# A change to a kernel

A Trainium2 kernel in raw Bass. Each change is traced through the code before it is run; then its result is given, and at the end why.

## The inputs

From the reference program:

~~~python
kernel_name = 'mk_adj_resnorm_d1_adj_r2_9b4b28'
_drawn_inputs = setup_inputs
def setup_inputs(seed: int=0):
    np.random.seed(seed)
    _w = jnp.asarray
    def _rec_inputs():
        import jax
        import jax.numpy as jnp
        _gk = jax.random.key(seed)
        x = -0.0005207 + 1.001 * jax.random.normal(jax.random.fold_in(_gk, 1), (4096, 128), jnp.float32)
        _a = jax.random.bernoulli(jax.random.fold_in(_gk, 2), 0.000976562, (4096, 4096))
        _a = jnp.logical_or(_a, jnp.eye(4096, dtype=bool))
        _af = _a.astype(jnp.float32)
        _af = _af * jax.random.uniform(jax.random.fold_in(_gk, 3), (4096, 4096), jnp.float32, 0.05, 1)
        adj = _af
        return (x, adj)
    x, adj = _rec_inputs()
    def _L0_gnn_setup():
        import jax, jax.numpy as jnp
        import numpy as np
        N, IN_DIM, HID = (4096, 128, 128)
        def _gcn_layer(x, adj, W, b):
            d_inv_sqrt = (jnp.sum(adj, axis=1) + 1e-09) ** (-0.5)
            msg = d_inv_sqrt[:, None] * adj * d_inv_sqrt[None, :] @ x
            return jax.nn.relu(msg @ W + b)
        key = jax.random.key(seed)
        ks = jax.random.split(key, 9)
        feature_x = jax.random.normal(ks[0], (N, IN_DIM), dtype=jnp.float32)
        spatial_x = jax.random.normal(ks[1], (N, IN_DIM), dtype=jnp.float32)
        adj = jax.random.uniform(ks[2], (N, N), dtype=jnp.float32)
        s_in = 1.0 / np.sqrt(IN_DIM)
        s_hid = 1.0 / np.sqrt(2 * HID)
        W_f = jax.random.uniform(ks[3], (IN_DIM, HID), dtype=jnp.float32, minval=-s_in, maxval=s_in)
        b_f = jax.random.uniform(ks[4], (HID,), dtype=jnp.float32, minval=-s_in, maxval=s_in)
        W_s = jax.random.uniform(ks[5], (IN_DIM, HID), dtype=jnp.float32, minval=-s_in, maxval=s_in)
        b_s = jax.random.uniform(ks[6], (HID,), dtype=jnp.float32, minval=-s_in, maxval=s_in)
        W_att = jax.random.uniform(ks[7], (2 * HID, 1), dtype=jnp.float32, minval=-s_hid, maxval=s_hid)
        b_att = jax.random.uniform(ks[8], (1,), dtype=jnp.float32, minval=-s_hid, maxval=s_hid)
        return {'feature_x': feature_x, 'spatial_x': spatial_x, 'adj': adj, 'W_f': W_f, 'b_f': b_f, 'W_s': W_s, 'b_s': b_s, 'W_att': W_att, 'b_att': b_att}
    _L0_gnn_all = _L0_gnn_setup()
    _L0_gnn_in = {k: v for k, v in _L0_gnn_all.items() if k in ('spatial_x', 'W_f', 'b_f', 'W_s', 'b_s', 'W_att', 'b_att')}
    del _L0_gnn_all
    return {'x': x, 'adj': adj, 'L0_gnn_spatial_x': _L0_gnn_in['spatial_x'], 'L0_gnn_W_f': _L0_gnn_in['W_f'], 'L0_gnn_b_f': _L0_gnn_in['b_f'], 'L0_gnn_W_s': _L0_gnn_in['W_s'], 'L0_gnn_b_s': _L0_gnn_in['b_s'], 'L0_gnn_W_att': _L0_gnn_in['W_att'], 'L0_gnn_b_att': _L0_gnn_in['b_att']}
def setup_inputs(seed=0):
    import zlib
    import numpy as np
    out = dict(_drawn_inputs(seed))
    spreads = {}
    factors = {'L0_gnn_b_f': 3.271, 'L0_gnn_b_s': 2.998, 'L0_gnn_W_att': 5.685}
    for name, (base, spread) in spreads.items():
        noise = np.random.default_rng([zlib.crc32(name.encode()), seed]).standard_normal(out[name].shape)
        drawn = base * np.exp(spread * noise) if base else spread * noise
        out[name] = jnp.asarray(drawn.astype(out[name].dtype))
    for name, factor in factors.items():
        out[name] = (out[name] * factor).astype(out[name].dtype)
    return out
~~~

## The kernel

This version passes the check below. Lines that stand in the diff are not repeated here, as marked.

~~~python
from contextlib import ExitStack
import concourse.bass as bass
from concourse import mybir
ALU = mybir.AluOpType
ACT = mybir.ActivationFunctionType
AX = mybir.AxisListType
F32 = mybir.dt.float32
F32R = mybir.dt.float32r
P = 128
IB = 512
GT = 4
RAWS = 3
# ... lines 13 to 25 stand in the diff
    H = W_f.shape[1]
    H2 = 2 * H
# ... lines 28 to 60 stand in the diff
    watt_v = W_att.rearrange("h a -> a h").to_broadcast([P, H2])
    batt_v = b_att.rearrange("(a h) -> a h", a=1).to_broadcast([P, 1])
    with ExitStack() as ctx:
        def sb(name, shape, dt=F32):
            return ctx.enter_context(nc.sbuf_tensor(name, shape, dt))
        def ps(name, shape, dt=F32):
            return ctx.enter_context(nc.psum_tensor(name, shape, dt))
        def sem(name):
            return ctx.enter_context(nc.semaphore(name))
        raw = sb("raw", [P, RAWS, BLK])
        nat = sb("nat", [P, NATS, N // 2])
        Ah = sb("Ah", [P, SPLITS, BLK], F32R)
        Al = sb("Al", [P, SPLITS, BLK], F32R)
        acc = sb("acc", [P, G, 2, IB])
        Yh = sb("Yh", [P, YRING, H2], F32R)
# ... lines 76 to 81 stand in the diff
        epsc = sb("epsc", [P, 1])
        Wfs = sb("Wfs", [P, H2])
# ... lines 84 to 103 stand in the diff
        Yl_ok = sem("Yl_ok")
        high_ok = sem("high_ok")
        low_ok = sem("low_ok")
        early_done = sem("early_done")
        half_done = sem("half_done")
        evac_ok = sem("evac_ok")
        w_ok = sem("w_ok")
        z_ok = sem("z_ok")
        relu_ok = sem("relu_ok")
        dif_ok = sem("dif_ok")
# ... lines 114 to 207 stand in the diff
                mm = pe.matmul(to, Yh[:, t % YRING, hs], low, start=False, stop=last)
# ... lines 209 to 250 stand in the diff
                if k >= SPLITS:
                    item_done(dve, k - SPLITS)
                for a, b in pieces(k):
                    raw_here(dve, k, a)
                    dve.wait_ge(high_ok, GT * k + b)
# ... lines 256 to 261 stand in the diff
                if r >= YRING:
                    item_done(dve, 8 * (r // GT - 1) - 1)
                dve.scalar_tensor_tensor(out=Yl[:, r % YRING, :], in0=xs[:, r, :], scalar=D[:, r:r + 1],
# ... lines 265 to 329 stand in the diff
                if k >= SPLITS:
                    item_done(act, k - SPLITS)
                for a, b in pieces(k):
# ... lines 333 to 422 stand in the diff
    from concourse.bass_utils import run_bass_kernel_spmd
# ... lines 424 to 435 stand in the diff
    args.append(nc.dram_tensor("out", inputs["x"].shape, F32, kind="ExternalOutput").ap())
    build(nc, *args)
    return run_bass_kernel_spmd(nc, [arrays], core_ids=[0]).results[0]["out"]
~~~

## The check

Each version is built for the chip and then run in the instruction-level simulator with its race detector on. The run must end, and the outputs must be finite and agree with the reference within bounds. A version can fail by a data race, a semaphore race, a deadlock, NaN or inf, wrong values, a read of memory that it has not written, or a refusal by the build. The simulator fills memory that was never written with NaN and refuses most reads of bytes that still belong to an earlier tile. The race detector takes semaphore waits and drains, with what follows from them, as order. Queue order serves between TensorE's matmuls and transposes, except in the row-tile case below; on another engine it does not order a compute instruction's write after an earlier compute instruction's read, whatever the distance. It also counts as data races, when nothing orders them, two engines on one PSUM bank and 32-partition quadrant, reads included; two matmuls from different row tiles of one tiling mode into one bank and quadrant; and two Pool instructions in which different Q7 cores both read or both write the same 16 partitions, the cores being counted from each operand's start partition. A wait on an engine's compute instruction covers its earlier compute instructions. Most reads of SBUF or PSUM bytes last written under another tensor's name are refused, padding included.

## Change 1, to the kernel above

~~~diff
--- before.py
+++ after.py
@@ -13,13 +13,36 @@
 SPLITS = 3
 NATS = 3
 YRING = 8
-ROWS = 6
+ROWS = 10
 def plan(T):
     G = T // GT
-    items = [[(g, t) for g in range(4)] for t in range(GT)]
-    items += [[(g, t) for t in range(GT)] for g in range(4, G)]
-    items += [[(g, s * GT + t) for t in range(GT)] for s in range(1, G) for g in range(G)]
-    return items
+    runs, items = [], []
+    def spread(gs, tiles):
+        new = [len(runs) + i for i in range(len(gs))]
+        runs.extend((g, tiles, i) for i, g in enumerate(gs))
+        items.extend([(e, t) for e in new] for t in tiles)
+    def column(gs, tiles):
+        new = [len(runs) + i for i in range(len(gs))]
+        runs.extend((g, tiles, i % 4) for i, g in enumerate(gs))
+        blocks = [(e, t) for e in new for t in tiles]
+        items.extend(blocks[i:i + 4] for i in range(0, len(blocks), 4))
+    low_gs, high_gs = list(range(4)), list(range(4, G))
+    for tiles in ([0, 1], [2, 3]):
+        spread(low_gs, tiles)
+        column(high_gs, tiles)
+    for s in range(1, G - 2):
+        tiles = list(range(s * GT, (s + 1) * GT))
+        if s <= 2:
+            spread(low_gs, tiles)
+            column(high_gs, tiles)
+        else:
+            column(low_gs + high_gs, tiles)
+    first = len(runs)
+    s6, s7 = list(range((G - 2) * GT, (G - 1) * GT)), list(range((G - 1) * GT, T))
+    runs.extend((g, s6 + s7, g % 3) for g in range(G))
+    order = [(0, s6), (1, s6), (0, s7), (1, s7)] + [(g, s) for g in range(2, G) for s in (s6, s7)]
+    items.extend([(first + g, t) for t in s] for g, s in order)
+    return runs, items
 def build(nc, At, adj, xs_in, W_f, W_s, b_f, b_s, W_att, b_att, out):
     N = adj.shape[0]
     F = W_f.shape[0]
@@ -28,33 +51,71 @@
     T = N // P
     G = T // GT
     assert F == P and H == P and T % GT == 0 and G == 8
-    items = plan(T)
+    runs, items = plan(T)
     K = len(items)
+    FINAL = K - 2 * G
+    FIRST_LAST = len(runs) - G
     BLK = GT * IB
-    def sum_of(k):
-        return 3 if k < 4 else k
-    def item_of(e):
-        return 3 if e < 4 else e
-    FINAL = K - G
-    def pair(e):
-        return e % 4 if e < FINAL else (e - FINAL) % 3
-    def before_in_pair(e):
-        return max((d for d in range(max(0, e - 4), e) if pair(d) == pair(e)), default=None)
-    def halves_at(k):
-        if k < 7:
-            return [(k + 1, 0), (k + 1, 1)]
-        n = 16 + (k - 7)
-        return [(n // 2, n % 2)] if n < 2 * T else []
-    def y_before(k):
-        rows = [r for r in range(1, T) if (r - 1 if r < 8 else 9 + 2 * (r - 8)) == k - 1]
-        return ([0] if k == 0 else []) + rows
-    NL = T
+    assert K == T * G // GT
+    def sweeps(k):
+        order, i = [], 0
+        while i < GT:
+            n = i
+            while n < GT and items[k][n][0] == items[k][i][0]:
+                n += 1
+            order += [(j, half) for half in range(2) for j in range(i, n)]
+            i = n
+        return order
+    done_no, last_signal, end_item = {}, {}, {}
+    for k in range(K):
+        for j, half in sweeps(k):
+            e, t = items[k][j]
+            if t == runs[e][1][-1]:
+                done_no[e, half] = len(done_no) + 1
+                last_signal[k] = ("half", len(done_no))
+                end_item[e] = k
+        j, half = sweeps(k)[-1]
+        e, t = items[k][j]
+        if t != runs[e][1][-1]:
+            last_signal[k] = ("early", 1 + sum(s == "early" for s, n in last_signal.values()))
+    evac_order = sorted(range(len(runs)), key=lambda e: done_no[e, 0])
+    evac_no = {e: i for i, e in enumerate(evac_order)}
+    ends = [end_item[FIRST_LAST + g] for g in range(G)]
+    def same_pair_before(e):
+        return max((evac_no[d] for d in range(e) if runs[d][2] == runs[e][2]), default=None)
+    def same_group_before(e):
+        return max((evac_no[d] for d in range(e) if runs[d][0] == runs[e][0]), default=None)
+    STEADY = 12
+    halves = {k: [] for k in range(K)}
+    for k, r in [(0, 0), (1, 1), (4, 2), (5, 3), (8, 4), (9, 5), (10, 6), (11, 7)]:
+        halves[k] = [(r, 0), (r, 1)]
+    n, k = 16, STEADY
+    while n < 2 * T:
+        for _ in range(2 if (k - STEADY) % 3 == 0 else 1):
+            if n < 2 * T:
+                halves[k].append((n // 2, n % 2))
+                n += 1
+        k += 1
+    def y_position(r):
+        whole = next(k for k in range(K) if (r, 1) in halves[k])
+        s = r // GT
+        if s < 2:
+            return whole
+        free = (s - 1) * G + 2 + (r % GT if s < G - 1 else 0)
+        return max(whole, free)
+    y_at = {k: [] for k in range(K)}
+    for r in range(T):
+        y_at[y_position(r)].append(r)
     H_F, H_S, H_ALL = slice(0, H), slice(H, H2), slice(0, H2)
-    Y_OUT, XS = slice(H2, H2 + F), slice(H2 + F, H2 + 2 * F)
-    L_GATE, L_Y, L_NORM = 1, 3, 5
+    Y_OUT = slice(H2, H2 + F)
+    L_MIX, L_JOIN, L_NORM = 4, 6, 7
+    TAIL = G - 1
+    def group_at(k, lag):
+        return next((g for g in range(G) if FINAL + (ends[g] - FINAL) + lag == k), None)
     At_v = At.rearrange("(k p c) -> k p c", p=P, c=BLK)
     adj_v = adj.rearrange("(r p) (h c) -> r h p c", p=P, h=2)
-    xs_v = xs_in.rearrange("(m t p) f -> m p t f", t=GT, p=P)
+    adj_q = adj.rearrange("(r p) (q c) -> r q p c", p=P, q=4)
+    xs_v = xs_in.rearrange("(m p t f) -> m p t f", p=P, t=GT, f=H2)
     out_v = out.rearrange("(r p) f -> r p f", p=P)
     bf_v = b_f.rearrange("(a h) -> a h", a=1).to_broadcast([P, H])
     bs_v = b_s.rearrange("(a h) -> a h", a=1).to_broadcast([P, H])
@@ -76,6 +137,7 @@
         Yl = sb("Yl", [P, YRING, H2], F32R)
         xs = sb("xs", [P, T, H2])
         rs = sb("rs", [P, T, 2])
+        rs0 = sb("rs0", [P, 6])
         dg = sb("dg", [P, T])
         D = sb("D", [P, T])
         mhalf = sb("mhalf", [P, 1])
@@ -84,20 +146,25 @@
         bias = sb("bias", [P, H2])
         watt = sb("watt", [P, H2])
         batt = sb("batt", [P, 1])
-        fin = sb("fin", [P, ROWS, 2 * H2])
+        fin = sb("fin", [P, ROWS, H2 + F])
         junk = sb("junk", [P, 2, H2])
+        dead = sb("dead", [P, H2])
         lg = sb("lg", [P, ROWS, 2])
         st6 = sb("st6", [P, 6])
-        mv = sb("mv", [P, ROWS, 4])
+        mv = sb("mv", [P, ROWS, 5])
         sums = ps("sums", [P, 4, 2, IB])
         raw_in = [sem(f"raw_in{i}") for i in range(RAWS)]
         raw0_in = [sem(f"raw0_in{i}") for i in range(GT)]
+        raw1_in = [sem(f"raw1_in{i}") for i in range(GT)]
         nat_in = [sem(f"nat_in{i}") for i in range(NATS)]
-        xs_sem = [sem(f"xs_in{i}") for i in range(2)]
+        nat0_in = [sem(f"nat0_in{i}") for i in range(4)]
+        x_first = sem("x_first")
+        xs_sem = [sem(f"xs_in{i}") for i in range(G)]
         const_in = sem("const_in")
         pool_const = sem("pool_const")
         rs_act = sem("rs_act")
         rs_dve = sem("rs_dve")
+        part_ok = sem("part_ok")
         dg_ok = sem("dg_ok")
         D_ok = sem("D_ok")
         Yh_ok = sem("Yh_ok")
@@ -114,94 +181,96 @@
         res_ok = sem("res_ok")
         hw_ok = sem("hw_ok")
         logit_ok = sem("logit_ok")
+        dlogit_ok = sem("dlogit_ok")
         gate_ok = sem("gate_ok")
         y_ok = sem("y_ok")
         stats_ok = sem("stats_ok")
         aggr_ok = sem("aggr_ok")
         vare_ok = sem("vare_ok")
         rstd_ok = sem("rstd_ok")
+        shift_ok = sem("shift_ok")
         norm_ok = sem("norm_ok")
         stored = sem("stored")
         block = ctx.enter_context(nc.Block())
         def item_done(eng, k):
-            if k < 3:
-                eng.wait_ge(early_done, k + 1)
-            else:
-                eng.wait_ge(half_done, 2 * (sum_of(k) + 1))
+            which, n = last_signal[k]
+            eng.wait_ge(half_done if which == "half" else early_done, n)
         def raw_here(eng, k, piece):
             if k == 0:
                 eng.wait_ge(raw0_in[piece], 16)
-            elif k % RAWS == 0:
-                eng.wait_ge(raw_in[0], 16 * (k // RAWS))
+            elif k == 1:
+                eng.wait_ge(raw1_in[piece], 16)
             else:
-                eng.wait_ge(raw_in[k % RAWS], 16 * (k // RAWS + 1))
+                slot = k % RAWS
+                before = 1 if slot < 2 else 0
+                eng.wait_ge(raw_in[slot], 16 * (k // RAWS + 1 - before))
         def pieces(k):
-            return [(i, i + 1) for i in range(GT)] if k == 0 else [(0, GT)]
+            return [(i, i + 1) for i in range(GT)] if k < 2 else [(0, GT)]
         def nat_here(eng, n):
-            eng.wait_ge(nat_in[n % NATS], 16 * (n // NATS + 1))
-        def nat_summed(eng, n):
-            if n == 1:
-                eng.wait_ge(rs_dve, 1)
+            slot = n % NATS
+            before = 1 if slot < 2 else 0
+            eng.wait_ge(nat_in[slot], 16 * (n // NATS + 1 - before))
+        def rows_summed(eng, n):
+            if n < 2:
+                eng.wait_ge(rs_act, 1 + n)
+                eng.wait_ge(rs_dve, 1 + n)
             else:
-                eng.wait_ge(rs_act, n if n > 1 else 1)
-        def rows_summed(eng, r):
-            eng.wait_ge(rs_act, 1 if r == 0 else 2 * r + 1)
-            if r == 0:
-                eng.wait_ge(rs_dve, 1)
-        rows_of = [(FINAL + u // GT, (items[FINAL + u // GT][0][0]) * GT + u % GT) for u in range(T)]
+                eng.wait_ge(rs_act, n + 1)
         @block.sync
         def _(sp):
             def load_item(k):
                 if k >= RAWS:
                     sp.wait_ge(low_ok, GT * (k - RAWS + 1))
-                if k == 0:
+                if k < 2:
                     for i in range(GT):
-                        sp.dma_start(raw[:, 0, i * IB:(i + 1) * IB],
-                                     At_v[0, :, i * IB:(i + 1) * IB]).then_inc(raw0_in[i], 16)
+                        sp.dma_start(raw[:, k, i * IB:(i + 1) * IB],
+                                     At_v[k, :, i * IB:(i + 1) * IB]).then_inc((raw0_in, raw1_in)[k][i], 16)
                 else:
                     sp.dma_start(raw[:, k % RAWS, :], At_v[k]).then_inc(raw_in[k % RAWS], 16)
             def load_half(r, h):
                 n = 2 * r + h
+                if r == 0:
+                    for q in (2 * h, 2 * h + 1):
+                        sp.dma_start(nat[:, h, (q % 2) * (N // 4):(q % 2 + 1) * (N // 4)],
+                                     adj_q[0, q]).then_inc(nat0_in[q], 16)
+                    return
                 if n >= NATS:
-                    nat_summed(sp, n - NATS)
+                    rows_summed(sp, n - NATS)
                 sp.dma_start(nat[:, n % NATS, :], adj_v[r, h]).then_inc(nat_in[n % NATS], 16)
             def load_x(m):
-                if m >= 2:
-                    sp.wait_ge(xs_sem[m % 2], 16 * (m // 2))
-                sp.dma_start(xs[:, m * GT:(m + 1) * GT, :], xs_v[m]).then_inc(xs_sem[m % 2], 16)
-            load_half(0, 0)
-            load_half(0, 1)
-            load_x(0)
+                sp.dma_start(xs[:, m * GT:(m + 1) * GT, :], xs_v[m]).then_inc(xs_sem[m], 16)
             for k in range(K):
+                for r, h in halves[k]:
+                    load_half(r, h)
+                if k == 0:
+                    sp.dma_start(xs[:, 0:1, :], xs_v[0, :, 0:1, :]).then_inc(x_first, 16)
+                if k == 1:
+                    sp.dma_start(xs[:, 1:GT, :], xs_v[0, :, 1:GT, :]).then_inc(xs_sem[0], 16)
                 load_item(k)
-                for r, h in halves_at(k):
-                    load_half(r, h)
-                if k == 2:
+                if k == 6:
                     load_x(1)
-                if k == 5:
+                if k % G == 3 and k > G and k // G + 1 < G:
+                    load_x(k // G + 1)
+                if k == 3 * G:
                     sp.dma_start(Wfs[:, 0:H], W_f).then_inc(const_in, 16)
                     sp.dma_start(Wfs[:, H:H2], W_s).then_inc(const_in, 16)
                     sp.dma_start(bias[:, 0:H], bf_v).then_inc(const_in, 16)
                     sp.dma_start(bias[:, H:H2], bs_v).then_inc(const_in, 16)
                     sp.dma_start(watt[:, :], watt_v).then_inc(const_in, 16)
                     sp.dma_start(batt[:, :], batt_v).then_inc(const_in, 16)
-                if k % G == 4 and k > G and k // G + 1 < G:
-                    load_x(k // G + 1)
-            for u in range(T):
-                r = rows_of[u][1]
-                sp.wait_ge(norm_ok, u + 1)
+            for r in range(T):
+                sp.wait_ge(norm_ok, r + 1)
                 sp.dma_start(out_v[r], xs[:, r, 0:F]).then_inc(stored, 16)
             sp.wait_ge(stored, 16 * T)
         @block.tensor
         def _(pe):
-            def block_of(k, i, half):
-                g, t = items[k][i]
-                e = sum_of(k) if k >= 4 else g
-                first = i == 0 if k >= 4 else k == 0
-                last = i == GT - 1 if k >= 4 else k == 3
-                to = sums[:, pair(e), half, :]
+            def block_of(k, j, half):
+                e, t = items[k][j]
+                g, tiles, pair = runs[e]
+                first, last = t == tiles[0], t == tiles[-1]
+                to = sums[:, pair, half, :]
                 hs = slice(half * H, (half + 1) * H)
-                cols = slice(i * IB, (i + 1) * IB)
+                cols = slice(j * IB, (j + 1) * IB)
                 high, low = Ah[:, k % SPLITS, cols], Al[:, k % SPLITS, cols]
                 pe.matmul(to, Yh[:, t % YRING, hs], high, start=first, stop=False)
                 pe.matmul(to, Yl[:, t % YRING, hs], high, start=False, stop=False)
@@ -209,42 +278,38 @@
                 if last:
                     mm.then_inc(half_done, 1)
                 return mm
-            def weigh(u):
-                k, r = rows_of[u]
-                g = r // GT
-                if u % GT == 0:
-                    pe.wait_ge(evac_ok, 2 * (k + 1))
-                if u >= 2:
-                    pe.wait_ge(z_ok, u - 1)
-                cols = slice((r % GT) * P, (r % GT + 1) * P)
-                for half in range(2):
-                    mm = pe.matmul(sums[:, 3, u % 2, half * H:(half + 1) * H], acc[:, g, half, cols],
-                                   Wfs[:, half * H:(half + 1) * H], start=True, stop=True)
-                mm.then_inc(w_ok, 1)
+            def weigh(g):
+                pe.wait_ge(evac_ok, 2 * (evac_no[FIRST_LAST + g] + 1))
+                if g >= 1:
+                    pe.wait_ge(z_ok, GT * g)
+                for q in range(GT):
+                    for half in range(2):
+                        mm = pe.matmul(sums[:, 3, q // 2, (q % 2) * H2 + half * H:(q % 2) * H2 + (half + 1) * H],
+                                       acc[:, g, half, q * P:(q + 1) * P],
+                                       Wfs[:, half * H:(half + 1) * H], start=True, stop=True)
+                    mm.then_inc(w_ok, 1)
+            started = set()
             for k in range(K):
-                pe.wait_ge(Yl_ok, max(t for g, t in items[k]) + 1)
-                if k >= 4:
-                    old = before_in_pair(k)
-                    pe.wait_ge(evac_ok, 2 * (old + 1))
+                pe.wait_ge(Yl_ok, max(t for e, t in items[k]) + 1)
                 if k == FINAL:
                     pe.wait_ge(const_in, 16 * 6)
-                if k < 4:
-                    for i in range(GT):
-                        pe.wait_ge(low_ok, GT * k + i + 1)
-                        for half in range(2):
-                            mm = block_of(k, i, half)
-                    if k < 3:
-                        mm.then_inc(early_done, 1)
-                else:
+                if k >= 2:
                     pe.wait_ge(low_ok, GT * (k + 1))
-                    for half in range(2):
-                        for i in range(GT):
-                            block_of(k, i, half)
-                if k > FINAL:
-                    for u in range((k - 1 - FINAL) * GT, (k - FINAL) * GT):
-                        weigh(u)
-            for u in range(T - GT, T):
-                weigh(u)
+                for j, half in sweeps(k):
+                    if k < 2 and half == 0:
+                        pe.wait_ge(low_ok, GT * k + j + 1)
+                    e = items[k][j][0]
+                    if e not in started:
+                        started.add(e)
+                        if same_pair_before(e) is not None:
+                            pe.wait_ge(evac_ok, 2 * (same_pair_before(e) + 1))
+                    mm = block_of(k, j, half)
+                if last_signal[k][0] == "early":
+                    mm.then_inc(early_done, 1)
+                g = group_at(k, 1)
+                if g is not None:
+                    weigh(g)
+            weigh(TAIL)
         @block.vector
         def _(dve):
             def low(k):
@@ -256,6 +321,8 @@
                     dve.tensor_tensor(Al[:, k % SPLITS, a * IB:b * IB], raw[:, k % RAWS, a * IB:b * IB],
                                       Ah[:, k % SPLITS, a * IB:b * IB],
                                       ALU.subtract).then_inc(low_ok, b - a)
+                    if k < 2 and a == 0:
+                        y_low(k)
             def y_low(r):
                 dve.wait_ge(Yh_ok, r + 1)
                 dve.wait_ge(D_ok, r + 1)
@@ -265,65 +332,77 @@
                                          in1=Yh[:, r % YRING, :].bitcast(F32), op0=ALU.mult,
                                          op1=ALU.subtract).then_inc(Yl_ok, 1)
             def evacuate(e):
-                g = items[item_of(e)][e if e < 4 else 0][0]
+                g, tiles, pair = runs[e]
                 for half in range(2):
-                    dve.wait_ge(half_done, 2 * e + half + 1)
-                    if e < G:
-                        dve.tensor_copy(acc[:, g, half, :], sums[:, pair(e), half, :]).then_inc(evac_ok, 1)
+                    dve.wait_ge(half_done, done_no[e, half])
+                    if same_group_before(e) is None:
+                        dve.tensor_copy(acc[:, g, half, :], sums[:, pair, half, :]).then_inc(evac_ok, 1)
                     else:
-                        dve.wait_ge(evac_ok, 2 * (e - G) + half + 1)
-                        dve.tensor_tensor(acc[:, g, half, :], sums[:, pair(e), half, :], acc[:, g, half, :],
+                        dve.wait_ge(evac_ok, 2 * same_group_before(e) + half + 1)
+                        dve.tensor_tensor(acc[:, g, half, :], sums[:, pair, half, :], acc[:, g, half, :],
                                           ALU.add).then_inc(evac_ok, 1)
-            def affine(u):
-                r = rows_of[u][1]
-                dve.wait_ge(w_ok, u + 1)
-                if u == 0:
+            def affine(r):
+                q = r % GT
+                dve.wait_ge(w_ok, r + 1)
+                if r == 0:
                     dve.wait_ge(const_in, 16 * 6)
-                if u >= ROWS:
-                    dve.wait_ge(norm_ok, u - ROWS + 1)
-                dve.scalar_tensor_tensor(out=fin[:, u % ROWS, H_ALL], in0=sums[:, 3, u % 2, 0:H2],
+                if r >= ROWS:
+                    dve.wait_ge(norm_ok, r - ROWS + 1)
+                dve.scalar_tensor_tensor(out=fin[:, r % ROWS, H_ALL],
+                                         in0=sums[:, 3, q // 2, (q % 2) * H2:(q % 2 + 1) * H2],
                                          scalar=D[:, r:r + 1], in1=bias[:, :], op0=ALU.mult,
                                          op1=ALU.add).then_inc(z_ok, 1)
-            def join(u):
-                f = fin[:, u % ROWS, :]
-                dve.wait_ge(gate_ok, u + 1)
-                dve.wait_ge(dif_ok, u + 1)
-                dve.wait_ge(res_ok, u + 1)
-                dve.scalar_tensor_tensor(out=f[:, Y_OUT], in0=f[:, Y_OUT], scalar=lg[:, u % ROWS, 1:2],
-                                         in1=f[:, XS], op0=ALU.mult, op1=ALU.add).then_inc(y_ok, 1)
-                dve.wait_ge(y_ok, u + 1)
-                if u >= 1:
-                    dve.wait_ge(aggr_ok, u)
+            def tail_logit(r):
+                dve.wait_ge(relu_ok, r + 1)
+                if r > T - GT:
+                    dve.wait_ge(dlogit_ok, r - (T - GT))
+                dve.scalar_tensor_tensor(out=dead[:, :], in0=fin[:, r % ROWS, H_ALL], scalar=0.0,
+                                         in1=watt[:, :], op0=ALU.add, op1=ALU.mult,
+                                         accum_out=lg[:, r % ROWS, 0:1]).then_inc(dlogit_ok, 1)
+            def join(r):
+                f = fin[:, r % ROWS, :]
+                dve.wait_ge(gate_ok, r + 1)
+                dve.wait_ge(dif_ok, r + 1)
+                dve.wait_ge(res_ok, r + 1)
+                dve.scalar_tensor_tensor(out=f[:, Y_OUT], in0=f[:, Y_OUT], scalar=lg[:, r % ROWS, 1:2],
+                                         in1=xs[:, r, 0:F], op0=ALU.mult, op1=ALU.add).then_inc(y_ok, 1)
+                dve.wait_ge(y_ok, r + 1)
+                if r >= 1:
+                    dve.wait_ge(aggr_ok, r)
                 dve.bn_stats(st6[:, :], f[:, Y_OUT]).then_inc(stats_ok, 1)
-                dve.wait_ge(stats_ok, u + 1)
-                dve.bn_aggr(mv[:, u % ROWS, 0:2], st6[:, :]).then_inc(aggr_ok, 1)
-            def normalise(u):
-                r = rows_of[u][1]
-                dve.wait_ge(rstd_ok, u + 1)
-                dve.tensor_scalar(xs[:, r, 0:F], fin[:, u % ROWS, Y_OUT], mv[:, u % ROWS, 0:1],
-                                  mv[:, u % ROWS, 3:4], ALU.subtract, ALU.mult).then_inc(norm_ok, 1)
-            def beside(slot):
-                if slot < T:
-                    affine(slot)
-                if 0 <= slot - L_Y < T:
-                    join(slot - L_Y)
-                if 0 <= slot - L_NORM < T:
-                    normalise(slot - L_NORM)
-            nat_here(dve, 1)
-            dve.tensor_reduce(rs[:, 0, 1:2], nat[:, 1, :], AX.X, ALU.add).then_inc(rs_dve, 1)
-            for k in range(K + 3):
+                dve.wait_ge(stats_ok, r + 1)
+                dve.bn_aggr(mv[:, r % ROWS, 0:2], st6[:, :]).then_inc(aggr_ok, 1)
+            def of_group(g):
+                return range(g * GT, (g + 1) * GT)
+            for q in (1, 3):
+                dve.wait_ge(nat0_in[q], 16)
+                dve.tensor_reduce(rs0[:, q:q + 1], nat[:, q // 2, N // 4:N // 2], AX.X,
+                                  ALU.add).then_inc(rs_dve, 1)
+            for k in range(K + 2):
                 if k < K:
                     low(k)
-                for r in y_before(k):
-                    y_low(r)
-                for e in range(K):
-                    if item_of(e) == k - 2:
+                    for r in y_at[k]:
+                        if r >= 2:
+                            y_low(r)
+                g = group_at(k, L_MIX)
+                if g is not None:
+                    for r in of_group(g):
+                        affine(r)
+                for e in evac_order:
+                    if end_item[e] == k - 2:
                         evacuate(e)
-                if FINAL + 3 <= k:
-                    for u in range((k - 3 - FINAL) * GT, (k - 2 - FINAL) * GT):
-                        beside(u)
-            for slot in range(T, T + L_NORM):
-                beside(slot)
+                g = group_at(k, L_JOIN)
+                if g is not None:
+                    for r in of_group(g):
+                        join(r)
+            for r in of_group(TAIL):
+                affine(r)
+                join(r - GT)
+            for r in of_group(TAIL):
+                tail_logit(r)
+                if r > T - GT:
+                    join(r - 1)
+            join(T - 1)
         @block.scalar
         def _(act):
             def high(k):
@@ -333,90 +412,126 @@
                     raw_here(act, k, a)
                     act.activation(Ah[:, k % SPLITS, a * IB:b * IB], raw[:, k % RAWS, a * IB:b * IB],
                                    ACT.Copy).then_inc(high_ok, b - a)
+                    if k < 2 and a == 0:
+                        y_high(k)
             def row_sum(r, h):
                 n = 2 * r + h
+                if r == 0:
+                    act.wait_ge(nat0_in[2 * h], 16)
+                    act.activation(nat[:, h, 0:N // 4], nat[:, h, 0:N // 4], ACT.Copy,
+                                   accum_out=rs0[:, 2 * h:2 * h + 1]).then_inc(rs_act, 1)
+                    return
                 nat_here(act, n)
                 act.activation(nat[:, n % NATS, :], nat[:, n % NATS, :], ACT.Copy,
                                accum_out=rs[:, r, h:h + 1]).then_inc(rs_act, 1)
             def y_high(r):
-                m = r // GT
                 act.wait_ge(D_ok, r + 1)
-                act.wait_ge(xs_sem[m % 2], 16 * (m // 2 + 1))
+                if r == 0:
+                    act.wait_ge(x_first, 16)
+                else:
+                    act.wait_ge(xs_sem[r // GT], 16)
                 if r >= YRING:
                     item_done(act, 8 * (r // GT - 1) - 1)
                 act.activation(Yh[:, r % YRING, :], xs[:, r, :], ACT.Copy,
                                scale=D[:, r:r + 1]).then_inc(Yh_ok, 1)
-            def relu(u):
-                act.wait_ge(z_ok, u + 1)
-                act.activation(fin[:, u % ROWS, H_ALL], fin[:, u % ROWS, H_ALL], ACT.Relu).then_inc(relu_ok, 1)
-            def gate(u):
-                act.wait_ge(hw_ok, u + 1)
-                if u >= 2:
-                    act.wait_ge(logit_ok, u - 1)
-                act.activation(junk[:, u % 2, :], fin[:, u % ROWS, H_ALL], ACT.Copy,
-                               accum_out=lg[:, u % ROWS, 0:1]).then_inc(logit_ok, 1)
-                act.wait_ge(logit_ok, u + 1)
-                act.activation(lg[:, u % ROWS, 1:2], lg[:, u % ROWS, 0:1], ACT.Sigmoid,
+            def relu(r):
+                act.wait_ge(z_ok, r + 1)
+                act.activation(fin[:, r % ROWS, H_ALL], fin[:, r % ROWS, H_ALL], ACT.Relu).then_inc(relu_ok, 1)
+            def gate(r):
+                if r < T - GT:
+                    act.wait_ge(hw_ok, r + 1)
+                    if r >= 2:
+                        act.wait_ge(logit_ok, r - 1)
+                    act.activation(junk[:, r % 2, :], fin[:, r % ROWS, H_ALL], ACT.Copy,
+                                   accum_out=lg[:, r % ROWS, 0:1]).then_inc(logit_ok, 1)
+                    act.wait_ge(logit_ok, r + 1)
+                else:
+                    act.wait_ge(dlogit_ok, r - (T - GT) + 1)
+                act.activation(lg[:, r % ROWS, 1:2], lg[:, r % ROWS, 0:1], ACT.Sigmoid,
                                bias=batt[:, :]).then_inc(gate_ok, 1)
-            def beside(slot):
-                if slot < T:
-                    relu(slot)
-                if 0 <= slot - L_GATE < T:
-                    gate(slot - L_GATE)
-            row_sum(0, 0)
-            for k in range(K + 3):
-                if k == 0:
-                    high(0)
-                    y_high(0)
-                elif k < K:
+            def normalise(r):
+                act.wait_ge(shift_ok, r + 1)
+                act.activation(xs[:, r, 0:F], fin[:, r % ROWS, Y_OUT], ACT.Identity,
+                               bias=mv[:, r % ROWS, 4:5], scale=mv[:, r % ROWS, 3:4]).then_inc(norm_ok, 1)
+            def of_group(g):
+                return range(g * GT, (g + 1) * GT)
+            for k in range(K + 2):
+                if k < K:
+                    for r, h in halves[k]:
+                        row_sum(r, h)
                     high(k)
-                    for r in y_before(k):
-                        y_high(r)
-                if k < K:
-                    for r, h in halves_at(k):
-                        row_sum(r, h)
+                    for r in y_at[k]:
+                        if r >= 2:
+                            y_high(r)
                 if k == FINAL:
                     act.wait_ge(const_in, 16 * 6)
-                if FINAL + 3 <= k:
-                    for u in range((k - 3 - FINAL) * GT, (k - 2 - FINAL) * GT):
-                        beside(u)
-            for slot in range(T, T + L_GATE):
-                beside(slot)
+                g = group_at(k, L_NORM)
+                if g is not None:
+                    for r in of_group(g):
+                        normalise(r)
+                g = group_at(k, L_JOIN - 1)
+                if g is not None:
+                    for r in of_group(g):
+                        gate(r)
+                g = group_at(k, L_MIX)
+                if g is not None:
+                    for r in of_group(g):
+                        relu(r)
+            for r in of_group(TAIL):
+                gate(r - GT)
+                relu(r)
+            for r in of_group(TAIL):
+                normalise(r - GT)
+                gate(r)
+            for r in of_group(TAIL):
+                normalise(r)
         @block.gpsimd
         def _(pool):
             def degree(r):
-                rows_summed(pool, r)
+                rows_summed(pool, 2 * r + 1)
                 pool.tensor_scalar(dg[:, r:r + 1], rs[:, r, 0:1], rs[:, r, 1:2], 1e-9,
                                    ALU.add, ALU.add).then_inc(dg_ok, 1)
                 pool.wait_ge(dg_ok, r + 1)
                 pool.tensor_tensor(D[:, r:r + 1], dg[:, r:r + 1], mhalf[:, :], ALU.pow).then_inc(D_ok, 1)
-            def mix(u):
-                r = rows_of[u][1]
-                f = fin[:, u % ROWS, :]
-                pool.wait_ge(relu_ok, u + 1)
+            def degree_of_first():
+                rows_summed(pool, 0)
+                pool.tensor_scalar(rs0[:, 4:5], rs0[:, 0:1], rs0[:, 1:2], 1e-9,
+                                   ALU.add, ALU.add).then_inc(part_ok, 1)
+                rows_summed(pool, 1)
+                pool.wait_ge(part_ok, 1)
+                pool.tensor_scalar(dg[:, 0:1], rs0[:, 2:3], rs0[:, 3:4], rs0[:, 4:5],
+                                   ALU.add, ALU.add).then_inc(dg_ok, 1)
+                pool.wait_ge(dg_ok, 1)
+                pool.tensor_tensor(D[:, 0:1], dg[:, 0:1], mhalf[:, :], ALU.pow).then_inc(D_ok, 1)
+            def mix(r):
+                f = fin[:, r % ROWS, :]
+                pool.wait_ge(relu_ok, r + 1)
                 pool.tensor_tensor(f[:, Y_OUT], f[:, H_F], f[:, H_S], ALU.subtract).then_inc(dif_ok, 1)
-                pool.tensor_tensor(f[:, XS], xs[:, r, 0:F], f[:, H_S], ALU.add).then_inc(res_ok, 1)
-                pool.wait_ge(dif_ok, u + 1)
-                pool.wait_ge(res_ok, u + 1)
-                pool.tensor_tensor(f[:, H_ALL], f[:, H_ALL], watt[:, :], ALU.mult).then_inc(hw_ok, 1)
-            def deviation(u):
-                pool.wait_ge(aggr_ok, u + 1)
-                pool.tensor_tensor(mv[:, u % ROWS, 2:3], mv[:, u % ROWS, 1:2], epsc[:, :],
-                                   ALU.add).then_inc(vare_ok, 1)
-                pool.wait_ge(vare_ok, u + 1)
-                pool.tensor_tensor(mv[:, u % ROWS, 3:4], mv[:, u % ROWS, 2:3], mhalf[:, :],
-                                   ALU.pow).then_inc(rstd_ok, 1)
+                pool.tensor_tensor(xs[:, r, 0:F], xs[:, r, 0:F], f[:, H_S], ALU.add).then_inc(res_ok, 1)
+                if r < T - GT:
+                    pool.wait_ge(dif_ok, r + 1)
+                    pool.wait_ge(res_ok, r + 1)
+                    pool.tensor_tensor(f[:, H_ALL], f[:, H_ALL], watt[:, :], ALU.mult).then_inc(hw_ok, 1)
+            def deviation(r):
+                m = mv[:, r % ROWS, :]
+                pool.wait_ge(aggr_ok, r + 1)
+                pool.tensor_tensor(m[:, 2:3], m[:, 1:2], epsc[:, :], ALU.add).then_inc(vare_ok, 1)
+                pool.wait_ge(vare_ok, r + 1)
+                pool.tensor_tensor(m[:, 3:4], m[:, 2:3], mhalf[:, :], ALU.pow).then_inc(rstd_ok, 1)
+                pool.wait_ge(rstd_ok, r + 1)
+                pool.tensor_scalar(m[:, 4:5], m[:, 0:1], m[:, 3:4], -1.0, ALU.mult, ALU.mult).then_inc(shift_ok, 1)
             pool.memset(mhalf[:, :], -0.5).then_inc(pool_const, 1)
             pool.memset(epsc[:, :], 1e-5).then_inc(pool_const, 1)
             pool.wait_ge(pool_const, 2)
-            for r in range(T):
+            degree_of_first()
+            for r in range(1, T):
                 degree(r)
             pool.wait_ge(const_in, 16 * 6)
-            for slot in range(T + L_Y):
+            for slot in range(T + GT):
                 if slot < T:
                     mix(slot)
-                if slot >= L_Y:
-                    deviation(slot - L_Y)
+                if slot >= GT:
+                    deviation(slot - GT)
 def kernel(**inputs):
     import numpy as np
     import concourse.bacc as bacc
@@ -424,12 +539,15 @@
     nc = bacc.Bacc("TRN2", target_bir_lowering=False, num_devices=1)
     adj = np.ascontiguousarray(inputs["adj"])
     T = adj.shape[0] // P
-    At = np.empty((T // GT * (T // GT), P, GT, IB), adj.dtype)
-    for k, blocks in enumerate(plan(T)):
-        for i, (g, t) in enumerate(blocks):
-            At[k, :, i, :] = adj[g * IB:(g + 1) * IB, t * P:(t + 1) * P].T
-    arrays = {"in_At": At.reshape(-1), "in_adj": adj,
-              "in_xs": np.concatenate([inputs["x"], inputs["L0_gnn_spatial_x"]], axis=1)}
+    runs, items = plan(T)
+    At = np.empty((len(items), P, GT, IB), adj.dtype)
+    for k, blocks in enumerate(items):
+        for j, (e, t) in enumerate(blocks):
+            g = runs[e][0]
+            At[k, :, j, :] = adj[g * IB:(g + 1) * IB, t * P:(t + 1) * P].T
+    both = np.concatenate([inputs["x"], inputs["L0_gnn_spatial_x"]], axis=1)
+    both = both.reshape(T // GT, GT, P, -1).transpose(0, 2, 1, 3)
+    arrays = {"in_At": At.reshape(-1), "in_adj": adj, "in_xs": np.ascontiguousarray(both).reshape(-1)}
     for name in ["W_f", "W_s", "b_f", "b_s", "W_att", "b_att"]:
         arrays[f"in_{name}"] = np.ascontiguousarray(inputs[f"L0_gnn_{name}"])
     args = [nc.dram_tensor(name, a.shape, F32, kind="ExternalInput").ap() for name, a in arrays.items()]
~~~

### Trace

1. Hunks in order.
- `ROWS` becomes 10 and `plan` returns `runs, items`; PSUM pairs now live in `runs`.
- Schedule tables (`sweeps`, `done_no`, `last_signal`, `halves`, `y_at`, lags) are rebuilt, and `xs_v` and `adj_q` views change.
- New tensors are `rs0` and `dead`; `fin`, `mv` are resized. New semaphores are `raw1_in`, `nat0_in`, `x_first`, `part_ok`, `dlogit_ok`, `shift_ok`, with one `xs_sem` per group.
- Wait helpers and the sync loads are recounted.
- TensorE: `block_of` uses runs; `weigh(g)` handles four rows and places two row results in each bank of pair 3.
- VectorE: `affine`, `tail_logit`, `join`, evacuation by `evac_order`.
- ScalarE: quarter row sums, `gate`, and `normalise` moved here.
- Pool: `degree_of_first`, `mix` writing into `xs`, `deviation` with a shift.
- Host: `At` and `in_xs` relaid.

2. Space. Per partition: `raw` 24 KiB, `nat` 24, `Ah` and `Al` 48, `acc` 32, `Yh` and `Yl` 16, `xs` 32, `fin` 10·384·4 = 15, constants, `junk` and `dead` about 6. That is near 197 KiB plus a little, more than 5 KiB below the roughly 208 usable. `sums` is [4, 2, 512] fp32, all eight banks, unchanged.

3. Do the raw counts match? k = 0 and 1 use `raw0_in` and `raw1_in`. k = 2 expects 16·(0+1−0) = 16 on slot 2; k = 3 expects 16·(1+1−1) = 16 on slot 0, its first increment there; k = 5 expects 32 on slot 2. Each reload waits `low_ok` for the item three back, and `low` itself waits `high_ok`, so both readers are finished. The counts agree.

4. The nat ring: row 0 fills slots 0 and 1 by quarters on `nat0_in`. n = 3 reuses slot 0 after `rs_act` ≥ 1 and `rs_dve` ≥ 1. ScalarE reads quarter 0 and VectorE reads quarter 1, the first of each, so slot 0 is free. n = 2 expects 16 on slot 2, n = 3 expects 16 on slot 0. `rs_act` reaches n+1 after half n. `rs0` columns 0 to 3 are all written before `degree_of_first` reads them.

5. Are Y rows ready and ring slots free? Items 0 and 1 hold tiles 0 and 1 for four groups; items 2 and 3 hold the other groups; rows 2 and 3 arrive at k = 4 and 5, where items 4 and 5 use them. For r = 8 the wait is `item_done(7)`, and items 0 to 7 hold every use of tiles 0 to 3. For r = 28 the wait is item 47, position 50, and the first use is item FINAL+2 = 50. The loads of halves 16 to 63 at four per three items end near k = 47. No circular wait appears.

6. Accumulation pairs. Item 2 starts pairs 0 and 1 after runs 0 and 1 are evacuated, which VectorE does at k = 3; there `low(3)` needs only item 0. Item 4 needs pair 3 of run 7, evacuated at k = 5 after `low(5)`, which needs item 2. The final runs use `g % 3`, leaving pair 3, banks 6 and 7, for `weigh`; its previous run there, in sweep 5, is evacuated before the final ones, and `weigh` waits for a later `evac_ok`.

7. Now `weigh` against `affine`. The output is `sums[:, 3, q // 2, (q % 2) * H2 + half * H: ...]`: q = 0 takes columns 0 to 255 of bank 6, q = 1 columns 256 to 511 of bank 6, q = 2 and 3 share bank 7. Each q ends with `mm.then_inc(w_ok, 1)`, and no wait stands between q = 0 and q = 1. VectorE does `dve.wait_ge(w_ok, r + 1)` and reads `sums[:, 3, q // 2, ...]`. For r = 0 the wait is 1: it covers q = 0 only. The read of bank 6 may then run while q = 1's two matmuls write bank 6, all four quadrants. The PSUM page of the Trainium skill says two engines on one bank and quadrant collide even at disjoint columns.

8. Does an earlier VectorE wait cover q = 1? Final ends are FINAL+2, +3, +5, +7, ..., +15. Group 0 is weighed at FINAL+3 after that item's matmuls; `affine(0)` runs at FINAL+6. Before it, `low(FINAL+6)` waits `item_done(FINAL+3)`, whose signal is on a matmul issued before `weigh(0)`. The evacuation at FINAL+5 waits `half_done` of group 1, also on item FINAL+3. Item FINAL+4, the first signal after `weigh(0)`, is awaited on VectorE only by `low(FINAL+7)`. The `high_ok` wait brings in ScalarE, whose `high(FINAL+6)` waits the same item FINAL+3. `const_in` and `norm_ok` add nothing for r = 0.

9. Does TensorE wait for the read? `pe.wait_ge(z_ok, GT * g)` runs once per group and only for g ≥ 1; for group 0 none runs. So read 0 against write q = 1 is unordered in both directions. The same holds for r = 2 against q = 3 in bank 7, and again in other groups, including the tail.

10. The remaining places. Ring `fin`: `affine(10)` at FINAL+9 waits `norm_ok` 1; ScalarE issues group 0's normalise at FINAL+9 before relu of group 2, and its `shift_ok` follows from `deviation(0)` at Pool slot 4, which needs `relu(4)` at FINAL+7. No cycle there. `weigh(1)` waits `z_ok` 4, given by `affine(0..3)` at FINAL+6, which needs item FINAL+3 only. `mix` rewrites `xs[:, r, 0:F]` after the Y chain has consumed it, and `join` waits `res_ok`. The `accum_out` operands lie in SBUF; nothing there is plainly refused.

11. Weighing: build, early schedule and semaphore counts hold as traced, and the values look right. The bank sharing in `weigh` is unordered on every schedule, since the only wait is on `w_ok` of the row itself. The forecast is a data race, PSUM bank 6 between the matmuls of q = 1 and the read in `affine(0)`.

Verdict before the run: it fails with a data race (chance of passing: 5 in 100).

### Result

The version failed with a data race.

~~~text
PsumBankConflict: PSUM bank conflict (core 0): DVE READ(sums) and the earlier PE WRITE(sums) both use PSUM bank 6, partitions 0-31, and nothing orders them: the earlier instruction is PE instruction #1252 and engine DVE is only synchronized with PE instructions through #1250.
Prior Instruction I-1811 :  PE Matmult out=[dt.float32@sums_set+3456:[[4096, 128], [1, 128]]] in=[dt.float32@Wfs_set+128:[[256, 128], [1, 128]], dt.float32@acc_set+640:[[8192, 128], [1, 128]]] start_tensor_calc=True stop_tensor_calc=True tile_size=(128, 128) tile_position=(0, 0)  update:S[w_ok]++1
Current Instruction I-2899 : DVE TensorScalarPtr wait:S[const_in]>=96 out=[dt.float32@fin_set:[[3840, 128], [1, 256]]] in=[dt.float32@sums_set+3072:[[4096, 128], [1, 256]], dt.float32@D_set:[[32, 128], [1, 1]], dt.float32@bias_set:[[256, 128], [1, 256]]] op0=AluOpType.mult reverse0=False op1=AluOpType.add reverse1=False apply_transpose=False is_tensor_scalar_addr=False is_scalar_tensor_tensor=True is_tensor_tensor_scan=False negate_second_output=False  update:S[z_ok]++1
~~~

## Trying a fix

Step 7 found it: PE #1252 writes `sums`+3456, q = 1's second half in bank 6; `affine(0)` reads from 3072, synchronized only through #1250, q = 0. `affine` must await both rows per bank. Separately, ScalarE never normalises group 5: `ends[5] + L_NORM` is FINAL+18, past loop end FINAL+17.

~~~diff
--- before.py
+++ after.py
@@ -344,5 +344,5 @@
             def affine(r):
                 q = r % GT
-                dve.wait_ge(w_ok, r + 1)
+                dve.wait_ge(w_ok, r + 2 - r % 2)
                 if r == 0:
                     dve.wait_ge(const_in, 16 * 6)
@@ -478,4 +478,6 @@
                     for r in of_group(g):
                         relu(r)
+            for r in of_group(TAIL - 2):
+                normalise(r)
             for r in of_group(TAIL):
                 gate(r - GT)
~~~

The rounded count covers both writers of each bank; `weigh` issues all four rows after one `z_ok` wait, so no cycle arises. Without the second edit `affine(30)` would wait for `norm_ok` 21 while only 20 arrive, a deadlock. Rows 20 to 23 need `relu(24)` to `relu(27)` and joins at FINAL+17, all issued earlier. Totals become 32. Another fault hidden behind the first remains the main risk. Chance of passing: 85 in 100.

The patched version passed the check.

The run confirms the two edits together, in the simulator and not on a chip. The new `w_ok` count cures the bank fault and leaves odd rows' waits as they were. It gives up only an even row's start before its partner's matmuls end, the overlap at fault. The packing in `weigh` stays. The added `normalise` loop was never tested alone, so the deadlock forecast without it rests on the count from the code.

## Why change 1 failed

The deciding rule is in the PSUM page of the Trainium skill: two engines on one bank and quadrant need order, even at disjoint columns. Before the change `sums[:, 3, u % 2, ...]` gave neighbouring rows different banks, and `z_ok` guarded reuse. A run on the chip would be harmed if the accesses overlap: the page measures `PSUM_COLLISION` and wrong reads.

The trace in hindsight. Steps 7 to 9 decided it, and their order argument holds: the one-row wait, no later signal covering q = 1, and `z_ok` guarding only the next group.

Step 11 is false in "semaphore counts hold as traced". `group_at(k, L_NORM)` never yields group 5, and the failing version's tail normalises only groups 6 and 7, so `norm_ok` could reach at most 28 of the 32 that the stores await. It would stop sooner: with `affine(30)` held, `relu(30)` blocks ScalarE before group 6 is normalised. No run showed that deadlock; the patched version removes its cause with the loop over `of_group(TAIL - 2)`. Step 10 followed only group 0 through the `fin` ring and so missed it.

To carry over. When several rows' matmul results are packed into one PSUM bank, check that each read is ordered against every write to that bank in the quadrants it reads: it waits for the write, or the write waits for it. When a lag is added to a software pipeline, check by number that each group's last stage falls inside the loop or in the tail.
